# A change to a kernel

A Trainium2 kernel in raw Bass. Each change is traced through the code before it is run; then its result is given, and at the end why.

## The inputs

From the reference program:

~~~python
kernel_name = 'mk_seq_postln_d2_jaxref_r8_9af5e7'
~~~

The reference program's inputs, by name, type and shape:

~~~text
L0_attn_x: float32 [8, 256, 128]
L0_attn_Wq: float32 [128, 128]
L0_attn_Wk: float32 [128, 128]
L0_attn_Wv: float32 [128, 128]
L0_attn_Wo: float32 [128, 128]
L0_ffn_base_W: float32 [128, 128]
L0_ffn_base_b: float32 [128]
L0_ffn_shared_A: float32 [16, 128]
L0_ffn_shared_B: float32 [128, 16]
L0_ffn_routed_A: float32 [6, 16, 128]
L0_ffn_routed_B: float32 [6, 128, 16]
L0_ffn_router_W: float32 [6, 128]
L0_ffn_router_b: float32 [6]
L1_attn_w_qkv: float32 [384, 128]
L1_attn_w_conv1: float32 [128]
L1_ffn_w_gate: float32 [352, 128]
L1_ffn_w_up: float32 [352, 128]
L1_ffn_w_down: float32 [128, 352]
~~~

## The kernel

This version passes the check below. Parts that the changes do not touch are left out, as marked.

~~~python
from contextlib import ExitStack
import concourse.bass as bass
from concourse import mybir
F32 = mybir.dt.float32
I32 = mybir.dt.int32
ALU = mybir.AluOpType
ACT = mybir.ActivationFunctionType
AX_X = mybir.AxisListType.X
P = 128
MM = 512
FP4_BLOCK = 16
FP4_TOP = 6.0
MAGIC = float(2 ** 22)
MAGIC_FLOOR = 1.25 * MAGIC
TIE_DOWN = 1.0 - 2.0 ** -22
RSQRT_BITS = float(0x5F1FFFF9)
RSQRT_K, RSQRT_M = 0.703952253, 2.38924456
LN_EPS = 1e-5
def seq_layers(nc: bass.Bass, x_in, Wq, Wk, Wv, Wo, base_W, base_b, shared_A, shared_B, routed_A, routed_B,
               router_W, router_b, w_qkv, w_conv1, w_gate, w_up, w_down, out):
    B, S, D = x_in.shape
    TB = S // P
    NT = B * TB
    HEADS = 16
    HD = D // HEADS
    E, R, _ = routed_A.shape
    ER = E * R
    INNER = w_gate.shape[0]
    NB_X = D // FP4_BLOCK
    NB_H = INNER // FP4_BLOCK
    CH = [P, P, INNER - 2 * P]
    HALF_B, HALF_T = B // 2, NT // 2
    HALVES = 2
    QT = MM // D
    NQ = NT // QT
    UNITS = B
    assert D == P and TB == 2 and NT == 16 and E * R == 96 and QT == 4
    with ExitStack() as ctx:
        def sb(name, shape, dt=F32):
            return ctx.enter_context(nc.sbuf_tensor(name, shape, dt))
        def sem(name):
            return ctx.enter_context(nc.semaphore(name))
        psum = ctx.enter_context(nc.psum_tensor("psum", [P, 8, MM], F32))
        bank = [psum[:, i, :] for i in range(8)]
        ident = sb("ident", [P, P])
        cent = sb("cent", [P, P])
# ... lines 47 to 58 left out
        wagent = sb("wagent", [P, D]); wk2T = sb("wk2T", [P, D]); wv2C = sb("wv2C", [P, D])
# ... lines 60 to 64 left out
        attn = sb("attn", [P, B, D]); av_T = sb("av_T", [P, B, D]); mix = sb("mix", [P, B, D])
        junk = sb("junk", [P, 2 * QT, D])
        ss = sb("ss", [P, 4, NT]); var = sb("var", [P, 4, NT])
        rs = sb("rs", [P, 4, NT]); rs_a = sb("rs_a", [P, NT]); rs_b = sb("rs_b", [P, NT])
        lg = sb("lg", [P, NT, E]); lmax = sb("lmax", [P, NT]); le = sb("le", [P, NT, E]); ld_ = sb("ldiff", [P, NT, E])
        beat = sb("beat", [P, NT, E, E - 1]); rank = sb("rank", [P, NT, E]); top = sb("top", [P, NT, E])
        lsum = sb("lsum", [P, NT]); tsum = sb("tsum", [P, NT]); den = sb("den", [P, NT]); rden = sb("rden", [P, NT])
        gatew = sb("gatew", [P, NT, E]); hw = sb("hw", [P, NT, ER]); hwT = sb("hwT", [ER + 1, NT, P])
        agent = sb("agent", [P, NT]); agx = sb("agx", [P, HALVES, HALF_B]); krow = sb("krow", [HALF_B, HALVES, D]); kmax = sb("kmax", [HALF_B, HALVES])
# ... lines 74 to 77 left out
        prod = sb("prod", [P, NT, D])
# ... lines 79 to 83 left out
        GX = QT * D
# ... lines 85 to 88 left out
        HN = TB * INNER
        NBU = TB * NB_H
# ... lines 91 to 94 left out
        y4, x4 = x1T, x0
        y_bank = ((bank[2], bank[3], bank[6], bank[7]), (bank[4], bank[5], bank[2], bank[3]))
        chain_bank = (bank[4], bank[7])
        RS_READY = {(2, 3): 1, (3, 0): 2, (3, 1): 3, (3, 2): 4}
        names = ("rs ld_x0 ld_x1 ld_attn ld_gate ld_down ld_ffn ld_rb ld_agent ident_z ident cent mask pads ones "
                 "dve_step "
                 "w1_ps w1_sb w2_ps w2a_sb w2b_ps w2_sb w3_ps w3_sb wgu_n wgu_R wgu_c wgu_q wgu_ps wgu_sb wd_n wd_R wd_c wd_q wd_ps wd_sb "
                 "gram_ps gram_sb x0T_ps x0T_sb gq_ps gq_sb z_ps z_read zd ze attn avT_ps avT_sb mix_ps mix "
                 "y1_ps ss1 rs12 x1 x1_act x1T_ps x1T_sb hr_ps lg lge hw hwT_ps hwT_sb y2_ps ss2 x2 x2_act warm "
                 "agent agx_ps agx krow_ps krow_m krow_e kprob kT_ps kT vq_ps sc srow_ps srow_m srow_e sprob "
                 "sT_ps sT ux_ps ux vb_ps y3 ss3 x3 x3_act "
                 "x_n x_R x_c x_q x_q_first xqT_ps xqT_sb gu_ps sil h h_n h_R h_c h_q h_q_last hqT_ps hqT_sb y4_ps y4 ss4 x4 x4_last stored").split()
        s = {n: sem("s_" + n) for n in names}
        block = ctx.enter_context(nc.Block())
        def tok(ap):
            return ap.rearrange("b (p j) d -> p b j d", j=TB)
        @block.sync
        def _(sp):
            for k in range(HALVES):
# ... lines 114 to 116 left out
                if k == 0:
                    for i, w in enumerate((w_gate, w_up)):
                        sp.dma_start(wgu[:, 3 * i:3 * i + 2, :],
                                     w[0:2 * P, :].rearrange("(c p) d -> p c d", p=P)).then_inc(s["ld_gate"], 16)
                        sp.dma_start(wgu[0:CH[2], 3 * i + 2, :], w[2 * P:INNER, :]).then_inc(s["ld_gate"], 16)
            sp.dma_start(wbase[:, :], base_W).then_inc(s["ld_ffn"], 16)
            sp.dma_start(wsa[:, :], shared_A).then_inc(s["ld_ffn"], 16)
            sp.dma_start(wsb[:, :], shared_B).then_inc(s["ld_ffn"], 16)
# ... lines 125 to 137 left out
        def _(pool):
            pool.memset(ident[:, :], 0.0).then_inc(s["ident_z"], 1)
            pool.wait_ge(s["ident_z"], 1)
            pool.affine_select(out=ident[:, :], in_=ident[:, :], compare_op=ALU.not_equal, fill=1.0, base=0,
                               pattern=[[-1, P]], channel_multiplier=1).then_inc(s["ident"], 1)
            pool.wait_ge(s["ident"], 1)
            pool.tensor_scalar(cent[:, :], ident[:, :], 1.0, -1.0 / D, ALU.mult, ALU.add).then_inc(s["cent"], 1)
            pool.wait_ge(s["cent"], 1)
            pool.memset(wgu[CH[2]:P, 2:6:3, :], 0.0).then_inc(s["pads"], 1)
            pool.wait_ge(s["pads"], 1)
            pool.memset(head_mask[:, :], 1.0).then_inc(s["mask"], 1)
            pool.wait_ge(s["mask"], 1)
            pool.affine_select(out=head_mask[:, :], in_=head_mask[:, :], compare_op=ALU.is_ge, fill=0.0, base=0,
                               pattern=[[-HD, HEADS], [0, HD]], channel_multiplier=1).then_inc(s["mask"], 1)
            pool.wait_ge(s["mask"], 2)
            pool.affine_select(out=head_mask[:, :], in_=head_mask[:, :], compare_op=ALU.is_ge, fill=0.0, base=HD - 1,
                               pattern=[[HD, HEADS], [0, HD]], channel_multiplier=-1).then_inc(s["mask"], 1)
            pool.dma_start(rbias[:, :], router_b.rearrange("(a e) -> a e", a=1).to_broadcast([P, E])).then_inc(s["ld_rb"], 16)
            pool.wait_ge(s["mask"], 3)
            pool.memset(hwT[ER:ER + 1, :, :], 1.0).then_inc(s["ones"], 1)
            def blocks(ap):
                return ap.rearrange("p (b k) -> p b k", k=FP4_BLOCK)
            def fp4_value(q, scale, dst, done):
                pool.tensor_tensor(blocks(dst), blocks(q), scale.unsqueeze(2).to_broadcast([P, scale.shape[1], FP4_BLOCK]),
                                   ALU.mult).then_inc(s[done], 1)
            pool.wait_ge(s["ones"], 1)
            pool.wait_ge(s["wgu_c"], 1)
            fp4_value(w_n[:, 0:6 * D], w_s[:, 0:nbw], w_q[:, 0:6 * D], "wgu_q")
            pool.wait_ge(s["wd_c"], 1)
            pool.wait_ge(s["wgu_q"], 1)
            fp4_value(w_n[:, 6 * D:], w_s[:, nbw:], w_q[:, 6 * D:], "wd_q")
            before = [("wd_q", 1)]
            def input_value(g):
                n = QT * NB_X
                pool.wait_ge(s["x_c"], g + 1)
                pool.wait_ge(s[before[0][0]], before[0][1])
                fp4_value(x_n[:, g * GX:(g + 1) * GX], x_s[:, g * n:(g + 1) * n], x_q[:, g * GX:(g + 1) * GX], "x_q")
                before[0] = ("x_q", g)
            def hidden_value(u):
                i = u % 2
                pool.wait_ge(s["h_c"], u + 1)
                pool.wait_ge(s[before[0][0]], before[0][1])
                if u >= 2:
                    pool.wait_ge(s["hqT_ps"], TB * (u - 1))
                fp4_value(h_n[:, i, :], h_s[:, i, :], h_q[:, i, :], "h_q")
                before[0] = ("h_q", u + 1)
            input_value(1)
            for k in range(UNITS):
                if k in (2, 4):
                    input_value(k // 2 + 1)
                if k:
                    hidden_value(k - 1)
        WARM_PRODUCTS = {"agent sums A": 4, "key softmax A": 8, "score rows A": 2,
                         "score softmax B": 12, "token sums B": 2, "last units": 4, "last products": 2, "start": 6}
        @block.tensor
        def _(pe):
            def cols(b, n, w=D):
                return b[:, n * w:(n + 1) * w]
            def transposes(b, src, q):
                for i in range(QT):
                    m = pe.transpose(cols(b, i), src[:, q * QT + i, :], ident[:, :])
                return m
            def attn_weights():
                pe.wait_ge(s["ident"], 1)
                pe.wait_ge(s["ld_attn"], 64)
                pe.transpose(cols(bank[7], 0), wq[:, :], ident[:, :])
                pe.transpose(cols(bank[7], 1), wk[:, :], ident[:, :])
                pe.wait_ge(s["cent"], 1)
                pe.matmul(cols(bank[7], 2), wo[:, :], cent[:, :], start=True, stop=True).then_inc(s["w1_ps"], 1)
            def keep_warm(where, spare):
                for _ in range(WARM_PRODUCTS[where]):
                    pe.matmul(spare[:, 0:P], ident[:, :], ident[:, :], start=True, stop=True)
            def grams(k):
                pe.wait_ge(s[f"ld_x{k}"], 16)
                for i in range(HALF_B):
                    t = (k * HALF_B + i) * TB
                    for j in range(TB):
                        m = pe.matmul(cols(bank[k], i), x0[:, t + j, :], x0[:, t + j, :], start=(j == 0), stop=(j == TB - 1))
                m.then_inc(s["gram_ps"], 1)
            def x0_transposes(q):
                if q == 0:
                    pe.wait_ge(s["ident"], 1)
                if q >= 2:
                    pe.wait_ge(s["x0T_sb"], q - 1)
                transposes(bank[2 + q % 2], x0, q).then_inc(s["x0T_ps"], 1)
            def gram_q(k):
                pe.wait_ge(s["gram_sb"], k + 1)
                pe.wait_ge(s["w1_sb"], 1)
                for i in range(HALF_B):
                    m = pe.matmul(cols(bank[4 + k], i), gram[:, k * HALF_B + i, :], wqT[:, :], start=True, stop=True)
                m.then_inc(s["gq_ps"], 1)
            def scores(k):
                pe.wait_ge(s["gq_sb"], k + 1)
                b0 = k * HALF_B
                pe.matmul(bank[6 + k][:, :], wkT[:, :], gq[:, b0:b0 + HALF_B, :].rearrange("p b d -> p (b d)"),
                          start=True, stop=True).then_inc(s["z_ps"], 1)
# ... lines 234 to 241 left out
            def ffn_weights_end():
                pe.wait_ge(s["w2a_sb"], 1)
                pe.matmul(bank[3][:, 0:D], wsa[:, :], wsbC[:, :], start=False, stop=True).then_inc(s["w2b_ps"], 1)
            def attn_values(k):
                pe.wait_ge(s["attn"], k + 1)
                for i in range(HALF_B):
                    m = pe.matmul(cols(bank[k], i), attn[:, k * HALF_B + i, :], wv[:, :], start=True, stop=True)
                m.then_inc(s["avT_ps"], 1)
            def attn_map(k):
                pe.wait_ge(s["avT_sb"], k + 1)
                for i in range(HALF_B):
                    m = pe.matmul(cols(bank[4 + k], i), av_T[:, k * HALF_B + i, :], woC[:, :], start=True, stop=True)
                m.then_inc(s["mix_ps"], 1)
# ... lines 255 to 272 left out
            def experts_in(k):
                for q in (2 * k, 2 * k + 1):
                    pe.wait_ge(s["x1T_sb"], q + 1)
                    for i in range(QT):
                        m = pe.matmul(cols(y_bank[0][q], i, ER + E), x1T[:, q * QT + i, :], wraT[:, :], start=True, stop=True)
                    m.then_inc(s["hr_ps"], 1)
# ... lines 279 to 303 left out
            def agent_weights():
                pe.wait_ge(s["ld_agent"], 32)
                pe.wait_ge(s["mix"], 2)
                pe.matmul(bank[5][:, 0:D], wconv[:, :].to_broadcast([P, P]), wqkv[:, 0, :], start=True, stop=True)
                pe.transpose(bank[5][:, D:2 * D], wqkv[:, 1, :], ident[:, :])
                pe.matmul(bank[5][:, 2 * D:3 * D], wqkv[:, 2, :], cent[:, :], start=True, stop=True).then_inc(s["w3_ps"], 1)
# ... lines 310 to 316 left out
            def down_weights():
                pe.wait_ge(s["wd_q"], 1)
                for c in range(3):
                    m = pe.matmul(bank[5][0:CH[c], c * D:(c + 1) * D], w_q[:, 6 * D + c * P:6 * D + c * P + CH[c]], cent[:, :],
                                  start=True, stop=True)
                m.then_inc(s["wd_ps"], 1)
            def of(k):
                return range(k * HALF_T, (k + 1) * HALF_T)
# ... lines 325 to 332 left out
            def key_row(k):
                pe.wait_ge(s["agx"], k + 1)
                pe.matmul(chain_bank[k][0:HALF_B, 0:D], agx[:, k, :], wk2T[:, :], start=True, stop=True).then_inc(s["krow_ps"], 1)
            def key_column(k):
                pe.wait_ge(s["kprob"], k + 1)
                pe.transpose(chain_bank[k][:, 0:HALF_B], kprob[:, k, :], ident[0:HALF_B, 0:HALF_B]).then_inc(s["kT_ps"], 1)
            def value_query(k):
                pe.wait_ge(s["kT"], k + 1)
                for b in range(HALF_B):
                    m = pe.matmul(cols(chain_bank[k], b), kT[:, k, b:b + 1].to_broadcast([P, P]), wqkv[:, 2, :], start=True, stop=True)
                m.then_inc(s["vq_ps"], 1)
            def score_rows(k):
                pe.wait_ge(s["sc"], k + 1)
                for j in range(TB):
                    m = pe.transpose(chain_bank[k][0:HALF_B, j * P:(j + 1) * P], sc[:, k, j:HALF_T:TB], ident[:, :])
                m.then_inc(s["srow_ps"], 1)
            def score_columns(k):
                pe.wait_ge(s["sprob"], k + 1)
                for j in range(TB):
                    m = pe.transpose(chain_bank[k][:, j * HALF_B:(j + 1) * HALF_B], sprob[:, k, j, :], ident[0:HALF_B, 0:HALF_B])
                m.then_inc(s["sT_ps"], 1)
            def token_sums(k):
                pe.wait_ge(s["sT"], k + 1)
                for t in of(k):
                    b = t // TB % HALF_B
                    m = pe.matmul(chain_bank[k][:, b:b + 1], x2[:, t, :], sT[:, k, t % TB, b:b + 1], start=(t % TB == 0), stop=(t % TB == TB - 1))
                m.then_inc(s["ux_ps"], 1)
            def values(k):
                pe.wait_ge(s["ux"], k + 1)
                for b in range(HALF_B):
                    m = pe.matmul(cols(chain_bank[k], b), ux[:, k, b:b + 1].to_broadcast([P, P]), wv2C[:, :], start=True, stop=True)
                m.then_inc(s["vb_ps"], 1)
# ... lines 365 to 484 left out
        def _(act):
            for w, d in ((Wq, wq), (Wk, wk), (Wv, wv), (Wo, wo)):
                act.dma_start(d[:, :], w).then_inc(s["ld_attn"], 16)
            def copy(o, i, done):
                act.activation(o, i, ACT.Copy).then_inc(s[done], 1)
            def flat(t, lo, n):
                return t[:, lo:lo + n, :].rearrange("p t d -> p (t d)")
            def gram_copy(k):
                act.wait_ge(s["gram_ps"], k + 1)
                copy(flat(gram, k * HALF_B, HALF_B), bank[k], "gram_sb")
            def x0T_copy(q):
                act.wait_ge(s["x0T_ps"], q + 1)
                copy(flat(x0T, q * QT, QT), bank[2 + q % 2], "x0T_sb")
            def gq_copy(k):
                act.wait_ge(s["gq_ps"], k + 1)
                copy(flat(gq, k * HALF_B, HALF_B), bank[4 + k], "gq_sb")
            def heads_exp(k):
                act.wait_ge(s["zd"], k + 1)
                b0 = k * HALF_B
                act.activation(zc[:, b0:b0 + HALF_B, :], zc[:, b0:b0 + HALF_B, :], ACT.Exp,
                               scale=float(HD) ** -0.5).then_inc(s["ze"], 1)
            def avT_copy(k):
                act.wait_ge(s["avT_ps"], k + 1)
                copy(flat(av_T, k * HALF_B, HALF_B), bank[k], "avT_sb")
            def squares(layer, q, y_of, ready, done, free=None):
                act.wait_ge(s[ready], q + 1)
                if free:
                    act.wait_ge(s[free[0]], free[1])
                for i in range(QT):
                    t = q * QT + i
                    m = act.activation(junk[:, q % 2 * QT + i, :], y_of(t), ACT.Square, accum_out=ss[:, layer, t:t + 1])
                m.then_inc(s[done], 1)
            def first_squares(q):
                squares(0, q, lambda t: y_tile(0, t), "y1_ps", "ss1", (None, None, ("ss1", 1), ("ss1", 2))[q])
            def second_squares(q):
                squares(1, q, lambda t: y_tile(1, t), "y2_ps", "ss2", (("ss1", 3), ("ss1", 4), ("ss2", 1), ("ss2", 2))[q])
            def third_squares(q):
                squares(2, q, lambda t: y3[:, t, :], "y3", "ss3", (("ss2", 3), ("ss2", 4), ("ss3", 1), ("ss3", 2))[q])
            def odd_rows(layer, k):
                act.wait_ge(s["rs12"], 2 * layer + k + 1)
                for t in range((2 * k + 1) * QT, (2 * k + 2) * QT):
                    m = act.activation((x1, x2)[layer][:, t, :], y_tile(layer, t), ACT.Copy, scale=rs[:, layer, t:t + 1])
                m.then_inc(s[("x1_act", "x2_act")[layer]], 1)
            def y_tile(layer, t):
                return y_bank[layer][t // QT][:, (t % QT) * D:(t % QT + 1) * D]
            def x1T_copy(q):
                act.wait_ge(s["x1T_ps"], q + 1)
                copy(flat(x1T, q * QT, QT), bank[q % 2], "x1T_sb")
            def router_exp(k):
                act.wait_ge(s["lg"], k + 1)
                t0 = k * HALF_T
                act.activation(le[:, t0:t0 + HALF_T, :], ld_[:, t0:t0 + HALF_T, :], ACT.Exp).then_inc(s["lge"], 1)
            def hwT_copy(q):
                act.wait_ge(s["hwT_ps"], q + 1)
                copy(hwT[0:ER, q * QT:(q + 1) * QT, :].rearrange("p t d -> p (t d)"), bank[q % 2][0:ER, :], "hwT_sb")
            def small(k, ready, o, i, done):
                act.wait_ge(s[ready], k + 1)
                copy(o, i, done)
            def agx_copy(k):
                small(k, "agx_ps", agx[:, k, :], chain_bank[k][:, 0:HALF_B], "agx")
            def key_exp(k):
                act.wait_ge(s["krow_m"], k + 1)
                act.activation(krow[:, k, :], chain_bank[k][0:HALF_B, 0:D], ACT.Exp, bias=kmax[:, k:k + 1], scale=float(D) ** -0.5,
                               accum_out=ksum[:, k:k + 1]).then_inc(s["krow_e"], 1)
            def kT_copy(k):
                small(k, "kT_ps", kT[:, k, :], chain_bank[k][:, 0:HALF_B], "kT")
            def score_exp(k):
                act.wait_ge(s["srow_m"], k + 1)
                act.activation(srow[:, k, :], chain_bank[k][0:HALF_B, 0:TB * P], ACT.Exp, bias=smax[:, k:k + 1],
                               accum_out=ssum[:, k:k + 1]).then_inc(s["srow_e"], 1)
            def sT_copy(k):
                small(k, "sT_ps", sT[:, k, :, :].rearrange("p j b -> p (j b)"), chain_bank[k][:, 0:TB * HALF_B], "sT")
            def ux_copy(k):
                small(k, "ux_ps", ux[:, k, :], chain_bank[k][:, 0:HALF_B], "ux")
            def normalise(layer, q):
                y, x, done = {2: (y3, x3, "x3_act"), 3: (y4, x4, "x4")}[layer]
                act.wait_ge(s["rs"], RS_READY[layer, q])
                for i in range(QT):
                    t = q * QT + i
                    m = act.activation(x[:, t, :], y[:, t, :], ACT.Copy, scale=rs[:, layer, t:t + 1])
                m.then_inc(s[done], 1)
            def input_abs(g):
                act.wait_ge(s["x_n"], g + 1)
                act.activation(x_R[:, g * GX:(g + 1) * GX], x_n[:, g * GX:(g + 1) * GX], ACT.Abs, scale=MAGIC).then_inc(s["x_R"], 1)
            def input_T(g):
                act.wait_ge(s["xqT_ps"], g + 1)
                copy(flat(xqT, g * QT, QT), bank[4], "xqT_sb")
            def silu(u):
                if u >= 2:
                    act.wait_ge(s["h"], TB * (u - 1))
                for j in range(TB):
                    act.wait_ge(s["gu_ps"], TB * u + j + 1)
                    act.activation(sil[:, u % 2, j * INNER:(j + 1) * INNER], bank[2 * j][:, 0:INNER], ACT.Silu).then_inc(s["sil"], 1)
            def h_abs(u):
                act.wait_ge(s["h_n"], u + 1)
                act.activation(h_R[:, u % 2, :], h_n[:, u % 2, :], ACT.Abs, scale=MAGIC).then_inc(s["h_R"], 1)
# ... lines 581 to 587 left out
            def y4_squares(u):
                act.wait_ge(s["y4"], u + 1)
                if u >= QT:
                    act.wait_ge(s["ss4"], u - QT + 1)
                elif u == 0:
                    act.wait_ge(s["ss3"], NQ)
                for j in range(TB):
                    t = u * TB + j
                    m = act.activation(junk[:, t % (2 * QT), :], y4[:, t, :], ACT.Square, accum_out=ss[:, 3, t:t + 1])
                m.then_inc(s["ss4"], 1)
# ... lines 598 to 679 left out
            for k in range(UNITS + 3):
# ... lines 681 to 689 left out
                    input_T(k // 2 + 1)
                if k == 1:
                    normalise(2, 3)
                if 3 <= k < UNITS + 2:
                    y4_squares(k - 3)
                if k in (1, 3):
                    input_abs(k // 2 + 2)
# ... lines 697 to 701 left out
        def _(dve):
            steps = [0]
            def link(ins):
                steps[0] += 1
                ins.then_inc(s["dve_step"], 1)
                dve.wait_ge(s["dve_step"], steps[0])
            def mark(ins):
                steps[0] += 1
                ins.then_inc(s["dve_step"], 1)
                return steps[0]
            def after(step):
                dve.wait_ge(s["dve_step"], step)
            def blocks(ap):
                return ap.rearrange("p (b k) -> p b k", k=FP4_BLOCK)
            def each(ap):
                return ap.unsqueeze(2).to_broadcast([ap.shape[0], ap.shape[1], FP4_BLOCK])
            def fp4_scale(src, amax, scale, inv):
                link(dve.tensor_reduce(amax, blocks(src), AX_X, ALU.max, apply_absolute_value=True))
                link(dve.tensor_scalar(scale, amax, 1.0 / FP4_TOP, 1e-12, ALU.mult, ALU.max))
                link(dve.reciprocal(inv, scale))
            def fp4_norm(src, inv, dst, done):
                dve.scalar_tensor_tensor(out=blocks(dst), in0=blocks(src), scalar=TIE_DOWN, in1=each(inv),
                                         op0=ALU.mult, op1=ALU.mult).then_inc(s[done], 1)
            def fp4_sum(a, n, t):
                link(dve.scalar_tensor_tensor(out=t, in0=a, scalar=MAGIC_FLOOR, in1=n, op0=ALU.max, op1=ALU.add))
            def fp4_code(a, t, q, done):
                dve.scalar_tensor_tensor(out=q, in0=a, scalar=MAGIC_FLOOR, in1=t, op0=ALU.max, op1=ALU.subtract).then_inc(s[done], 1)
            def fp4_value(q, scale, dst, done):
                dve.tensor_tensor(blocks(dst), blocks(q), each(scale), ALU.mult).then_inc(s[done], 1)
            def rsqrt_step(i, layer, t0, n):
                v, y, a, b = var[:, layer, t0:t0 + n], rs[:, layer, t0:t0 + n], rs_a[:, t0:t0 + n], rs_b[:, t0:t0 + n]
                if i == 0:
                    return dve.tensor_scalar(v, ss[:, layer, t0:t0 + n], 1.0 / D, LN_EPS, ALU.mult, ALU.add)
                if i == 1:
                    return dve.tensor_scalar(y.bitcast(I32), v.bitcast(I32), -0.5, RSQRT_BITS, ALU.mult, ALU.add)
                k, m = ((-RSQRT_K, RSQRT_K * RSQRT_M), (-0.5, 1.5))[(i - 2) // 3]
                if i in (2, 5):
                    return dve.scalar_tensor_tensor(out=a, in0=y, scalar=k, in1=y, op0=ALU.mult, op1=ALU.mult)
                if i in (3, 6):
                    return dve.tensor_tensor(b, a, v, ALU.mult)
                return dve.scalar_tensor_tensor(out=y, in0=b, scalar=m, in1=y, op0=ALU.add, op1=ALU.mult)
            def rsqrt(layer, t0, n, done=None):
                for i in range(7):
                    link(rsqrt_step(i, layer, t0, n))
                if done:
                    rsqrt_step(7, layer, t0, n).then_inc(s[done], 1)
                else:
                    link(rsqrt_step(7, layer, t0, n))
            def over_features(ap):
                return ap.unsqueeze(2).to_broadcast([P, ap.shape[1], D])
            def tiles(b):
                return b[:, :].rearrange("p (t d) -> p t d", d=D)
            def normalise(layer, q, src, dst, done):
                dve.tensor_tensor(dst[:, q * QT:(q + 1) * QT, :], src, over_features(rs[:, layer, q * QT:(q + 1) * QT]),
                                  ALU.mult).then_inc(s[done], 1)
            WN = 6 * D
            wgu_f = wgu[:, :, :].rearrange("p c d -> p (c d)")
            def gate_up_first():
                dve.wait_ge(s["ld_gate"], 64)
                dve.wait_ge(s["pads"], 1)
                fp4_scale(wgu_f, w_am[:, 0:nbw], w_s[:, 0:nbw], w_r[:, 0:nbw])
                fp4_norm(wgu_f, w_r[:, 0:nbw], w_n[:, 0:WN], "wgu_n")
            def gate_up_sum():
                dve.wait_ge(s["wgu_R"], 1)
                fp4_sum(w_R[:, 0:WN], w_n[:, 0:WN], w_t[:, 0:WN])
            def gate_up_code():
                fp4_code(w_R[:, 0:WN], w_t[:, 0:WN], w_n[:, 0:WN], "wgu_c")
            def down_first():
                dve.wait_ge(s["ld_down"], 16)
                fp4_scale(wdn[:, :], w_am[:, nbw:], w_s[:, nbw:], w_r[:, nbw:])
                fp4_norm(wdn[:, :], w_r[:, nbw:], w_n[:, WN:], "wd_n")
            def down_second():
                dve.wait_ge(s["wd_R"], 1)
                fp4_sum(w_R[:, WN:], w_n[:, WN:], w_t[:, WN:])
                fp4_code(w_R[:, WN:], w_t[:, WN:], w_n[:, WN:], "wd_c")
            def heads(k):
                b0 = k * HALF_B
                zs = zm[:, b0:b0 + HALF_B, :]
                zck = zc[:, b0:b0 + HALF_B, :]
                dve.wait_ge(s["z_ps"], k + 1)
                if k == 0:
                    dve.wait_ge(s["mask"], 3)
                mk = head_mask[:, :].unsqueeze(1).to_broadcast([P, HALF_B, D])
                dve.tensor_tensor(zs, tiles(bank[6 + k]), mk, ALU.mult).then_inc(s["z_read"], 1)
                dve.wait_ge(s["z_read"], k + 1)
                link(dve.tensor_reduce(zck, zs.rearrange("p b (h i) -> p b i h", i=HD), AX_X, ALU.add))
                link(dve.tensor_reduce(zmax[:, b0:b0 + HALF_B], zck, AX_X, ALU.max))
                dve.tensor_tensor(zck, zck, zmax[:, b0:b0 + HALF_B].unsqueeze(2).to_broadcast([P, HALF_B, HD]),
                                  ALU.subtract).then_inc(s["zd"], 1)
            def heads_end(k):
# ... lines 792 to 797 left out
                dve.tensor_tensor(attn[:, b0:b0 + HALF_B, :].rearrange("p b (h i) -> p b h i", i=HD),
                                  zck.unsqueeze(2).to_broadcast([P, HALF_B, HEADS, HD]),
                                  head_mask[:, :].rearrange("p (h i) -> p h i", i=HD).unsqueeze(1).to_broadcast([P, HALF_B, HEADS, HD]),
                                  ALU.mult).then_inc(s["attn"], 1)
            def attn_map(k):
                b0 = k * HALF_B
                dve.wait_ge(s["mix_ps"], k + 1)
                dve.wait_ge(s["cent"], 1)
                dve.tensor_tensor(mix[:, b0:b0 + HALF_B, :], tiles(bank[4 + k]),
                                  cent[:, :].unsqueeze(1).to_broadcast([P, HALF_B, D]), ALU.add).then_inc(s["mix"], 1)
            def dot(a, b, out, sum_):
                return dve.scalar_tensor_tensor(out=out, in0=a, scalar=1.0, in1=b, op0=ALU.mult, op1=ALU.mult, accum_out=sum_)
            def norm_spread(layer, k):
                dve.wait_ge(s[("ss1", "ss2")[layer]], 2 * k + 2)
                rsqrt(layer, k * HALF_T, HALF_T, "rs12")
                dve.wait_ge(s["rs12"], 2 * layer + k + 1)
                if layer == 1:
                    half = slice(k * HALF_T, (k + 1) * HALF_T)
                    dve.tensor_tensor(agent[:, half], araw[:, half], rs[:, 1, half], ALU.mult).then_inc(s["agent"], 1)
            def even_rows(layer, k):
                q = 2 * k
                normalise(layer, q, tiles(y_bank[layer][q]), (x1, x2)[layer], ("x1", "x2")[layer])
            def router(k):
                t0 = k * HALF_T
                L = lg[:, t0:t0 + HALF_T, :]
                dve.wait_ge(s["ld_rb"], 16)
                def hr(q, lo, n):
                    return y_bank[0][q][:, 0:QT * (ER + E)].rearrange("p (t w) -> p t w", w=ER + E)[:, :, lo:lo + n]
                for q in (2 * k, 2 * k + 1):
                    dve.wait_ge(s["hr_ps"], q + 1)
                    link(dve.tensor_tensor(lg[:, q * QT:(q + 1) * QT, :], hr(q, ER, E),
                                           rbias[:, :].unsqueeze(1).to_broadcast([P, QT, E]), ALU.add))
# ... lines 830 to 848 left out
                for q in (2 * k, 2 * k + 1):
                    g = slice(q * QT, (q + 1) * QT)
                    dve.tensor_tensor(hw[:, g, :].rearrange("p t (e r) -> p t e r", r=R),
                                      hr(q, 0, ER).rearrange("p t (e r) -> p t e r", r=R),
                                      gatew[:, g, :].unsqueeze(3).to_broadcast([P, QT, E, R]), ALU.mult).then_inc(s["hw"], 1)
            def agent_dots(k):
                if k == 0:
                    dve.wait_ge(s["w3_sb"], 1)
                for q in (2 * k, 2 * k + 1):
                    dve.wait_ge(s["ss2"], q + 1)
                    for t in range(q * QT, (q + 1) * QT):
                        dot(tiles(y_bank[1][q])[:, t % QT, :], wagent[:, :], prod[:, t, :], araw[:, t:t + 1])
            def token_scores(k):
                dve.wait_ge(s["x2_act"], k + 1)
                dve.wait_ge(s["vq_ps"], k + 1)
                for t in range(k * HALF_T, (k + 1) * HALF_T):
                    i = t % HALF_T
                    m = dot(tiles(chain_bank[k])[:, i // TB, :], x2[:, t, :], prod[:, t, :], sc[:, k, i:i + 1])
                m.then_inc(s["sc"], 1)
            def key_max(k):
                dve.wait_ge(s["krow_ps"], k + 1)
                link(dve.tensor_reduce(kmax[:, k:k + 1], chain_bank[k][0:HALF_B, 0:D], AX_X, ALU.max))
                dve.tensor_scalar(kmax[:, k:k + 1], kmax[:, k:k + 1], -float(D) ** -0.5, None, ALU.mult).then_inc(s["krow_m"], 1)
            def key_prob(k):
                dve.wait_ge(s["krow_e"], k + 1)
                link(dve.reciprocal(krec[:, k:k + 1], ksum[:, k:k + 1]))
                dve.tensor_scalar(kprob[:, k, :], krow[:, k, :], krec[:, k:k + 1], None, ALU.mult).then_inc(s["kprob"], 1)
            def score_max(k):
                dve.wait_ge(s["srow_ps"], k + 1)
                dve.tensor_reduce(smax[:, k:k + 1], chain_bank[k][0:HALF_B, 0:TB * P], AX_X, ALU.max, negate=True).then_inc(s["srow_m"], 1)
            def score_prob(k):
                dve.wait_ge(s["srow_e"], k + 1)
                link(dve.reciprocal(srec[:, k:k + 1], ssum[:, k:k + 1]))
                dve.tensor_scalar(sprob[:, k, :, :].rearrange("b j p -> b (j p)"), srow[:, k, :], srec[:, k:k + 1], None, ALU.mult).then_inc(s["sprob"], 1)
            def agent_out(k):
                dve.wait_ge(s["vb_ps"], k + 1)
                for q in (2 * k, 2 * k + 1):
                    b0 = 2 * (q % 2)
                    dve.tensor_tensor(y3[:, q * QT:(q + 1) * QT, :].rearrange("p (b j) d -> p b j d", j=TB),
                                      tiles(chain_bank[k])[:, b0:b0 + 2, :].unsqueeze(2).to_broadcast([P, 2, TB, D]),
                                      x2[:, q * QT:(q + 1) * QT, :].rearrange("p (b j) d -> p b j d", j=TB),
                                      ALU.add).then_inc(s["y3"], 1)
            def xf(t, g):
                return t[:, g * GX:(g + 1) * GX]
            def input_first(g):
                src = x3[:, g * QT:(g + 1) * QT, :].rearrange("p t d -> p (t d)")
                n = QT * NB_X
                dve.wait_ge(s["x3"] if g < 3 else s["x3_act"], g + 1 if g < 3 else 1)
                fp4_scale(src, x_am[:, g * n:(g + 1) * n], x_s[:, g * n:(g + 1) * n], x_r[:, g * n:(g + 1) * n])
                fp4_norm(src, x_r[:, g * n:(g + 1) * n], xf(x_n, g), "x_n")
            def input_second(g):
                n = QT * NB_X
                dve.wait_ge(s["x_R"], g + 1)
                if g:
                    dve.wait_ge(s["x_c"], g)
                fp4_sum(xf(x_R, g), xf(x_n, g), x_t[:, :])
                fp4_code(xf(x_R, g), x_t[:, :], xf(x_n, g), "x_c")
            def hidden_mult(u):
                i = u % 2
                for j in range(TB):
                    tile = slice(j * INNER, (j + 1) * INNER)
                    dve.wait_ge(s["sil"], TB * u + j + 1)
                    dve.tensor_tensor(h[:, i, tile], sil[:, i, tile], bank[2 * j + 1][:, 0:INNER], ALU.mult).then_inc(s["h"], 1)
            def hidden_max(u):
                i = u % 2
                dve.wait_ge(s["h"], TB * (u + 1))
                return mark(dve.tensor_reduce(h_am[:, i, :], blocks(h[:, i, :]), AX_X, ALU.max, apply_absolute_value=True))
            def hidden_scale(u, maxima):
                i = u % 2
                if u >= 2:
                    dve.wait_ge(s["h_q"], u - 1)
                after(maxima)
                return mark(dve.tensor_scalar(h_s[:, i, :], h_am[:, i, :], 1.0 / FP4_TOP, 1e-12, ALU.mult, ALU.max))
            def hidden_inverse(u, scales):
                i = u % 2
                after(scales)
                return mark(dve.reciprocal(h_r[:, i, :], h_s[:, i, :]))
            def hidden_norm(u, inverses):
                i = u % 2
                after(inverses)
                fp4_norm(h[:, i, :], h_r[:, i, :], h_n[:, i, :], "h_n")
            def hidden_sum(u):
                i = u % 2
                dve.wait_ge(s["h_R"], u + 1)
                if u:
                    dve.wait_ge(s["h_c"], u)
                return mark(dve.scalar_tensor_tensor(out=h_t[:, :], in0=h_R[:, i, :], scalar=MAGIC_FLOOR, in1=h_n[:, i, :], op0=ALU.max, op1=ALU.add))
            def hidden_code(u, sums):
                i = u % 2
                after(sums)
                fp4_code(h_R[:, i, :], h_t[:, :], h_n[:, i, :], "h_c")
            def result(u):
                dve.wait_ge(s["y4_ps"], u + 1)
                dve.tensor_tensor(y4[:, u * TB:(u + 1) * TB, :], tiles(bank[7])[:, 0:TB, :], x3[:, u * TB:(u + 1) * TB, :],
                                  ALU.add).then_inc(s["y4"], 1)
            def spread(layer, squares, q0, n, done="rs"):
                dve.wait_ge(s[squares], (q0 + n) * (2 if layer == 3 else 1))
                rsqrt(layer, q0 * QT, n * QT, done)
            chain_at = [0]
            def spread_step(i, layer, t0, n, squares, count):
                if i == 0:
                    dve.wait_ge(s[squares], count)
                else:
                    after(chain_at[0])
                if i < 7:
                    chain_at[0] = mark(rsqrt_step(i, layer, t0, n))
                else:
                    rsqrt_step(i, layer, t0, n).then_inc(s["rs"], 1)
            def input_value_first():
                input_second(0)
                dve.wait_ge(s["x_c"], 1)
                fp4_value(xf(x_n, 0), x_s[:, 0:QT * NB_X], xf(x_q, 0), "x_q_first")
            def norm_input(q):
                spread(2, "ss3", q, 1, None)
                normalise(2, q, y3[:, q * QT:(q + 1) * QT, :], x3, "x3")
            gate_up_first()
            heads(0)
# ... lines 966 to 1001 left out
            input_first(1)
            agent_out(1)
            for k in range(UNITS + 3):
                chain = {0: None, 1: (2, 2 * QT, 2 * QT, "ss3", 4), 5: (3, 0, QT, "ss4", 2), 7: (3, QT, QT, "ss4", 4)}.get(k)
                if k < UNITS:
                    hidden_mult(k)
                if chain:
                    spread_step(0, *chain)
                if k < UNITS:
                    maxima = hidden_max(k)
                if k in (2, 4):
                    input_first(k // 2 + 1)
                if chain:
                    spread_step(1, *chain)
                if 1 <= k <= UNITS:
                    sums = hidden_sum(k - 1)
                if chain:
                    spread_step(2, *chain)
                if k < UNITS:
                    scales = hidden_scale(k, maxima)
                if chain:
                    spread_step(3, *chain)
                if k >= 3:
                    result(k - 3)
                if k in (0, 2, 4):
                    input_second(k // 2 + 1)
                if chain:
                    spread_step(4, *chain)
                if k < UNITS:
                    inverses = hidden_inverse(k, scales)
                if chain:
                    spread_step(5, *chain)
                if 1 <= k <= UNITS:
                    hidden_code(k - 1, sums)
                if chain:
                    spread_step(6, *chain)
                if k < UNITS:
                    hidden_norm(k, inverses)
                if chain:
                    spread_step(7, *chain)
                if k == UNITS:
                    i = (UNITS - 1) % 2
                    dve.wait_ge(s["h_c"], UNITS)
                    dve.wait_ge(s["hqT_ps"], TB * (UNITS - 2))
                    fp4_value(h_n[:, i, :], h_s[:, i, :], h_q[:, i, :], "h_q_last")
                if k == 1:
                    dve.wait_ge(s["rs"], 1)
                    normalise(2, 2, y3[:, 2 * QT:3 * QT, :], x3, "x3")
                if k == 9:
                    spread(3, "ss4", 2, 1)
            dve.wait_ge(s["y4"], UNITS)
            for t in range(NT - TB, NT):
                m = dot(y4[:, t, :], y4[:, t, :], prod[:, t, :], ss[:, 3, t:t + 1])
            link(m)
            dve.wait_ge(s["ss4"], UNITS - 1)
            rsqrt(3, 3 * QT, QT)
            normalise(3, 3, y4[:, 3 * QT:, :], x4, "x4_last")
_INS = ['L0_attn_x', 'L0_attn_Wq', 'L0_attn_Wk', 'L0_attn_Wv', 'L0_attn_Wo', 'L0_ffn_base_W', 'L0_ffn_base_b',
        'L0_ffn_shared_A', 'L0_ffn_shared_B', 'L0_ffn_routed_A', 'L0_ffn_routed_B', 'L0_ffn_router_W',
        'L0_ffn_router_b', 'L1_attn_w_qkv', 'L1_attn_w_conv1', 'L1_ffn_w_gate', 'L1_ffn_w_up', 'L1_ffn_w_down']
def kernel(**inputs):
# ... lines 1063 to 1068 left out
    for name in _INS:
        a = _np.ascontiguousarray(inputs[name])
        arrays[f"in_{name}"] = a
        args.append(nc.dram_tensor(f"in_{name}", a.shape, _mybir.dt.from_np(a.dtype), kind="ExternalInput").ap())
    x = arrays["in_L0_attn_x"]
    args.append(nc.dram_tensor("out_0", x.shape, _mybir.dt.from_np(x.dtype), kind="ExternalOutput").ap())
# ... lines 1075 to 1078 left out
~~~

## The check

Each version is built for the chip and then run in the instruction-level simulator with its race detector on. The run must end, and the outputs must be finite and agree with the reference within bounds. A version can fail by a data race, a semaphore race, a deadlock, NaN or inf, wrong values, a read of memory that it has not written, or a refusal by the build. The simulator fills memory that was never written with NaN and refuses most reads of bytes that still belong to an earlier tile.

## Change 1, to the kernel above

~~~diff
--- before.py
+++ after.py
@@ -13,8 +13,6 @@
 MAGIC = float(2 ** 22)
 MAGIC_FLOOR = 1.25 * MAGIC
 TIE_DOWN = 1.0 - 2.0 ** -22
-RSQRT_BITS = float(0x5F1FFFF9)
-RSQRT_K, RSQRT_M = 0.703952253, 2.38924456
 LN_EPS = 1e-5
 def seq_layers(nc: bass.Bass, x_in, Wq, Wk, Wv, Wo, base_W, base_b, shared_A, shared_B, routed_A, routed_B,
                router_W, router_b, w_qkv, w_conv1, w_gate, w_up, w_down, out):
@@ -65,7 +63,7 @@
         attn = sb("attn", [P, B, D]); av_T = sb("av_T", [P, B, D]); mix = sb("mix", [P, B, D])
         junk = sb("junk", [P, 2 * QT, D])
         ss = sb("ss", [P, 4, NT]); var = sb("var", [P, 4, NT])
-        rs = sb("rs", [P, 4, NT]); rs_a = sb("rs_a", [P, NT]); rs_b = sb("rs_b", [P, NT])
+        rs = sb("rs", [P, 4, NT]); minus_half = sb("minus_half", [P, NT])
         lg = sb("lg", [P, NT, E]); lmax = sb("lmax", [P, NT]); le = sb("le", [P, NT, E]); ld_ = sb("ldiff", [P, NT, E])
         beat = sb("beat", [P, NT, E, E - 1]); rank = sb("rank", [P, NT, E]); top = sb("top", [P, NT, E])
         lsum = sb("lsum", [P, NT]); tsum = sb("tsum", [P, NT]); den = sb("den", [P, NT]); rden = sb("rden", [P, NT])
@@ -95,12 +93,13 @@
         y4, x4 = x1T, x0
         y_bank = ((bank[2], bank[3], bank[6], bank[7]), (bank[4], bank[5], bank[2], bank[3]))
         chain_bank = (bank[4], bank[7])
-        RS_READY = {(2, 3): 1, (3, 0): 2, (3, 1): 3, (3, 2): 4}
-        names = ("rs ld_x0 ld_x1 ld_attn ld_gate ld_down ld_ffn ld_rb ld_agent ident_z ident cent mask pads ones "
+        RS_AT = {(0, 0): 1, (0, 1): 2, (1, 0): 3, (1, 1): 4, (2, 0): 5, (2, 1): 6, (2, 2): 7, (2, 3): 7,
+                 (3, 0): 8, (3, 1): 9, (3, 2): 10, (3, 3): 11}
+        names = ("rs var half ld_x0 ld_x1 ld_attn ld_gate ld_down ld_ffn ld_rb ld_agent ident_z ident cent mask pads ones "
                  "dve_step "
                  "w1_ps w1_sb w2_ps w2a_sb w2b_ps w2_sb w3_ps w3_sb wgu_n wgu_R wgu_c wgu_q wgu_ps wgu_sb wd_n wd_R wd_c wd_q wd_ps wd_sb "
                  "gram_ps gram_sb x0T_ps x0T_sb gq_ps gq_sb z_ps z_read zd ze attn avT_ps avT_sb mix_ps mix "
-                 "y1_ps ss1 rs12 x1 x1_act x1T_ps x1T_sb hr_ps lg lge hw hwT_ps hwT_sb y2_ps ss2 x2 x2_act warm "
+                 "y1_ps ss1 x1 x1_act x1T_ps x1T_sb hr_ps lg lge hw hwT_ps hwT_sb y2_ps ss2 x2 x2_act warm "
                  "agent agx_ps agx krow_ps krow_m krow_e kprob kT_ps kT vq_ps sc srow_ps srow_m srow_e sprob "
                  "sT_ps sT ux_ps ux vb_ps y3 ss3 x3 x3_act "
                  "x_n x_R x_c x_q x_q_first xqT_ps xqT_sb gu_ps sil h h_n h_R h_c h_q h_q_last hqT_ps hqT_sb y4_ps y4 ss4 x4 x4_last stored").split()
@@ -153,6 +152,8 @@
             pool.affine_select(out=head_mask[:, :], in_=head_mask[:, :], compare_op=ALU.is_ge, fill=0.0, base=HD - 1,
                                pattern=[[HD, HEADS], [0, HD]], channel_multiplier=-1).then_inc(s["mask"], 1)
             pool.dma_start(rbias[:, :], router_b.rearrange("(a e) -> a e", a=1).to_broadcast([P, E])).then_inc(s["ld_rb"], 16)
+            pool.memset(minus_half[:, :], -0.5).then_inc(s["half"], 1)
+            pool.wait_ge(s["half"], 1)
             pool.wait_ge(s["mask"], 3)
             pool.memset(hwT[ER:ER + 1, :, :], 1.0).then_inc(s["ones"], 1)
             def blocks(ap):
@@ -163,6 +164,18 @@
             pool.wait_ge(s["ones"], 1)
             pool.wait_ge(s["wgu_c"], 1)
             fp4_value(w_n[:, 0:6 * D], w_s[:, 0:nbw], w_q[:, 0:6 * D], "wgu_q")
+            variances = [0]
+            def inverse_root(layer, t0, n, squares, count):
+                v = var[:, layer, t0:t0 + n]
+                variances[0] += 1
+                pool.wait_ge(s[squares], count)
+                pool.tensor_scalar(v, ss[:, layer, t0:t0 + n], 1.0 / D, LN_EPS, ALU.mult, ALU.add).then_inc(s["var"], 1)
+                pool.wait_ge(s["var"], variances[0])
+                pool.tensor_tensor(rs[:, layer, t0:t0 + n], v, minus_half[:, 0:n], ALU.pow).then_inc(s["rs"], 1)
+            inverse_root(0, 0, HALF_T, "ss1", 2)
+            inverse_root(0, HALF_T, HALF_T, "ss1", 4)
+            inverse_root(1, 0, HALF_T, "ss2", 2)
+            inverse_root(1, HALF_T, HALF_T, "ss2", 4)
             pool.wait_ge(s["wd_c"], 1)
             pool.wait_ge(s["wgu_q"], 1)
             fp4_value(w_n[:, 6 * D:], w_s[:, nbw:], w_q[:, 6 * D:], "wd_q")
@@ -181,12 +194,19 @@
                     pool.wait_ge(s["hqT_ps"], TB * (u - 1))
                 fp4_value(h_n[:, i, :], h_s[:, i, :], h_q[:, i, :], "h_q")
                 before[0] = ("h_q", u + 1)
+            inverse_root(2, 0, QT, "ss3", 1)
+            inverse_root(2, QT, QT, "ss3", 2)
             input_value(1)
+            inverse_root(2, 2 * QT, 2 * QT, "ss3", 4)
             for k in range(UNITS):
                 if k in (2, 4):
                     input_value(k // 2 + 1)
                 if k:
                     hidden_value(k - 1)
+                if k in (5, 7):
+                    inverse_root(3, (k - 5) // 2 * QT, QT, "ss4", k - 3)
+            inverse_root(3, 2 * QT, QT, "ss4", 6)
+            inverse_root(3, 3 * QT, QT, "ss4", 8)
         WARM_PRODUCTS = {"agent sums A": 4, "key softmax A": 8, "score rows A": 2,
                          "score softmax B": 12, "token sums B": 2, "last units": 4, "last products": 2, "start": 6}
         @block.tensor
@@ -521,7 +541,9 @@
             def third_squares(q):
                 squares(2, q, lambda t: y3[:, t, :], "y3", "ss3", (("ss2", 3), ("ss2", 4), ("ss3", 1), ("ss3", 2))[q])
             def odd_rows(layer, k):
-                act.wait_ge(s["rs12"], 2 * layer + k + 1)
+                act.wait_ge(s["rs"], RS_AT[layer, k])
+                if layer == 1:
+                    act.wait_ge(s["agent"], k + 1)
                 for t in range((2 * k + 1) * QT, (2 * k + 2) * QT):
                     m = act.activation((x1, x2)[layer][:, t, :], y_tile(layer, t), ACT.Copy, scale=rs[:, layer, t:t + 1])
                 m.then_inc(s[("x1_act", "x2_act")[layer]], 1)
@@ -558,7 +580,7 @@
                 small(k, "ux_ps", ux[:, k, :], chain_bank[k][:, 0:HALF_B], "ux")
             def normalise(layer, q):
                 y, x, done = {2: (y3, x3, "x3_act"), 3: (y4, x4, "x4")}[layer]
-                act.wait_ge(s["rs"], RS_READY[layer, q])
+                act.wait_ge(s["rs"], RS_AT[layer, q])
                 for i in range(QT):
                     t = q * QT + i
                     m = act.activation(x[:, t, :], y[:, t, :], ACT.Copy, scale=rs[:, layer, t:t + 1])
@@ -690,7 +712,7 @@
                     input_T(k // 2 + 1)
                 if k == 1:
                     normalise(2, 3)
-                if 3 <= k < UNITS + 2:
+                if 3 <= k:
                     y4_squares(k - 3)
                 if k in (1, 3):
                     input_abs(k // 2 + 2)
@@ -728,25 +750,6 @@
                 dve.scalar_tensor_tensor(out=q, in0=a, scalar=MAGIC_FLOOR, in1=t, op0=ALU.max, op1=ALU.subtract).then_inc(s[done], 1)
             def fp4_value(q, scale, dst, done):
                 dve.tensor_tensor(blocks(dst), blocks(q), each(scale), ALU.mult).then_inc(s[done], 1)
-            def rsqrt_step(i, layer, t0, n):
-                v, y, a, b = var[:, layer, t0:t0 + n], rs[:, layer, t0:t0 + n], rs_a[:, t0:t0 + n], rs_b[:, t0:t0 + n]
-                if i == 0:
-                    return dve.tensor_scalar(v, ss[:, layer, t0:t0 + n], 1.0 / D, LN_EPS, ALU.mult, ALU.add)
-                if i == 1:
-                    return dve.tensor_scalar(y.bitcast(I32), v.bitcast(I32), -0.5, RSQRT_BITS, ALU.mult, ALU.add)
-                k, m = ((-RSQRT_K, RSQRT_K * RSQRT_M), (-0.5, 1.5))[(i - 2) // 3]
-                if i in (2, 5):
-                    return dve.scalar_tensor_tensor(out=a, in0=y, scalar=k, in1=y, op0=ALU.mult, op1=ALU.mult)
-                if i in (3, 6):
-                    return dve.tensor_tensor(b, a, v, ALU.mult)
-                return dve.scalar_tensor_tensor(out=y, in0=b, scalar=m, in1=y, op0=ALU.add, op1=ALU.mult)
-            def rsqrt(layer, t0, n, done=None):
-                for i in range(7):
-                    link(rsqrt_step(i, layer, t0, n))
-                if done:
-                    rsqrt_step(7, layer, t0, n).then_inc(s[done], 1)
-                else:
-                    link(rsqrt_step(7, layer, t0, n))
             def over_features(ap):
                 return ap.unsqueeze(2).to_broadcast([P, ap.shape[1], D])
             def tiles(b):
@@ -808,9 +811,7 @@
             def dot(a, b, out, sum_):
                 return dve.scalar_tensor_tensor(out=out, in0=a, scalar=1.0, in1=b, op0=ALU.mult, op1=ALU.mult, accum_out=sum_)
             def norm_spread(layer, k):
-                dve.wait_ge(s[("ss1", "ss2")[layer]], 2 * k + 2)
-                rsqrt(layer, k * HALF_T, HALF_T, "rs12")
-                dve.wait_ge(s["rs12"], 2 * layer + k + 1)
+                dve.wait_ge(s["rs"], RS_AT[layer, k])
                 if layer == 1:
                     half = slice(k * HALF_T, (k + 1) * HALF_T)
                     dve.tensor_tensor(agent[:, half], araw[:, half], rs[:, 1, half], ALU.mult).then_inc(s["agent"], 1)
@@ -857,7 +858,8 @@
                 for q in (2 * k, 2 * k + 1):
                     dve.wait_ge(s["ss2"], q + 1)
                     for t in range(q * QT, (q + 1) * QT):
-                        dot(tiles(y_bank[1][q])[:, t % QT, :], wagent[:, :], prod[:, t, :], araw[:, t:t + 1])
+                        m = dot(tiles(y_bank[1][q])[:, t % QT, :], wagent[:, :], prod[:, t, :], araw[:, t:t + 1])
+                link(m)
             def token_scores(k):
                 dve.wait_ge(s["x2_act"], k + 1)
                 dve.wait_ge(s["vq_ps"], k + 1)
@@ -941,25 +943,12 @@
                 dve.wait_ge(s["y4_ps"], u + 1)
                 dve.tensor_tensor(y4[:, u * TB:(u + 1) * TB, :], tiles(bank[7])[:, 0:TB, :], x3[:, u * TB:(u + 1) * TB, :],
                                   ALU.add).then_inc(s["y4"], 1)
-            def spread(layer, squares, q0, n, done="rs"):
-                dve.wait_ge(s[squares], (q0 + n) * (2 if layer == 3 else 1))
-                rsqrt(layer, q0 * QT, n * QT, done)
-            chain_at = [0]
-            def spread_step(i, layer, t0, n, squares, count):
-                if i == 0:
-                    dve.wait_ge(s[squares], count)
-                else:
-                    after(chain_at[0])
-                if i < 7:
-                    chain_at[0] = mark(rsqrt_step(i, layer, t0, n))
-                else:
-                    rsqrt_step(i, layer, t0, n).then_inc(s["rs"], 1)
             def input_value_first():
                 input_second(0)
                 dve.wait_ge(s["x_c"], 1)
                 fp4_value(xf(x_n, 0), x_s[:, 0:QT * NB_X], xf(x_q, 0), "x_q_first")
             def norm_input(q):
-                spread(2, "ss3", q, 1, None)
+                dve.wait_ge(s["rs"], RS_AT[2, q])
                 normalise(2, q, y3[:, q * QT:(q + 1) * QT, :], x3, "x3")
             gate_up_first()
             heads(0)
@@ -1002,59 +991,35 @@
             input_first(1)
             agent_out(1)
             for k in range(UNITS + 3):
-                chain = {0: None, 1: (2, 2 * QT, 2 * QT, "ss3", 4), 5: (3, 0, QT, "ss4", 2), 7: (3, QT, QT, "ss4", 4)}.get(k)
                 if k < UNITS:
                     hidden_mult(k)
-                if chain:
-                    spread_step(0, *chain)
                 if k < UNITS:
                     maxima = hidden_max(k)
                 if k in (2, 4):
                     input_first(k // 2 + 1)
-                if chain:
-                    spread_step(1, *chain)
                 if 1 <= k <= UNITS:
                     sums = hidden_sum(k - 1)
-                if chain:
-                    spread_step(2, *chain)
                 if k < UNITS:
                     scales = hidden_scale(k, maxima)
-                if chain:
-                    spread_step(3, *chain)
                 if k >= 3:
                     result(k - 3)
                 if k in (0, 2, 4):
                     input_second(k // 2 + 1)
-                if chain:
-                    spread_step(4, *chain)
                 if k < UNITS:
                     inverses = hidden_inverse(k, scales)
-                if chain:
-                    spread_step(5, *chain)
                 if 1 <= k <= UNITS:
                     hidden_code(k - 1, sums)
-                if chain:
-                    spread_step(6, *chain)
                 if k < UNITS:
                     hidden_norm(k, inverses)
-                if chain:
-                    spread_step(7, *chain)
                 if k == UNITS:
                     i = (UNITS - 1) % 2
                     dve.wait_ge(s["h_c"], UNITS)
                     dve.wait_ge(s["hqT_ps"], TB * (UNITS - 2))
                     fp4_value(h_n[:, i, :], h_s[:, i, :], h_q[:, i, :], "h_q_last")
                 if k == 1:
-                    dve.wait_ge(s["rs"], 1)
+                    dve.wait_ge(s["rs"], RS_AT[2, 2])
                     normalise(2, 2, y3[:, 2 * QT:3 * QT, :], x3, "x3")
-                if k == 9:
-                    spread(3, "ss4", 2, 1)
-            dve.wait_ge(s["y4"], UNITS)
-            for t in range(NT - TB, NT):
-                m = dot(y4[:, t, :], y4[:, t, :], prod[:, t, :], ss[:, 3, t:t + 1])
-            link(m)
-            dve.wait_ge(s["ss4"], UNITS - 1)
-            rsqrt(3, 3 * QT, QT)
+            dve.wait_ge(s["rs"], RS_AT[3, 3])
             normalise(3, 3, y4[:, 3 * QT:, :], x4, "x4_last")
 _INS = ['L0_attn_x', 'L0_attn_Wq', 'L0_attn_Wk', 'L0_attn_Wv', 'L0_attn_Wo', 'L0_ffn_base_W', 'L0_ffn_base_b',
         'L0_ffn_shared_A', 'L0_ffn_shared_B', 'L0_ffn_routed_A', 'L0_ffn_routed_B', 'L0_ffn_router_W',
~~~

### Trace

1. The hunks in order.
 - Constants `RSQRT_BITS`, `RSQRT_K` and `RSQRT_M` go.
 - `rs_a` and `rs_b` go; `minus_half` [P, 16] comes.
 - `RS_READY` becomes `RS_AT`; semaphores `var` and `half` are added, `rs12` is dropped.
 - Pool memsets `minus_half`, and gains eleven `inverse_root` calls that write `var` and `rs`.
 - ACT: `odd_rows` waits on `rs` and, for layer 1, `agent`; `normalise` uses `RS_AT`; `y4_squares` also runs at k = 10.
 - DVE: `rsqrt_step`, `rsqrt`, `spread` and `spread_step` go; `norm_spread`, `norm_input`, the k == 1 normalise and the last normalise wait on `rs`; `agent_dots` gains `link(m)`; the final `dot` loop into `ss[:, 3]` goes.

2. New names. `minus_half` is written by `pool.memset(minus_half[:, :], -0.5).then_inc(s["half"], 1)`, and Pool then waits `half` >= 1 before any `inverse_root`. All of [P, 16] is filled; reads are `minus_half[:, 0:n]` with n = 8 or 4. `var` is a tensor and also a key of `s`, so the two do not clash. SBUF loses 64 bytes per partition on balance, and the semaphore count rises by one net. Closed.

3. Operand legality. `pool.tensor_scalar(v, ss..., 1.0 / D, LN_EPS, mult, add)` has the form of the existing `cent` instruction. `pool.tensor_tensor(rs, v, minus_half, ALU.pow)` has three SBUF fp32 operands of shape [128, n], so the ban on GpSimd touching PSUM is respected. Whether `pow` is accepted in this form is not stated by the Trainium skill. The base is a mean square plus 1e-5, strictly positive, so the power yields neither NaN nor inf. This leaves a residual risk of a refusal and no printed fault.

4. Do the `RS_AT` numbers match the Pool order? The calls are: layer 0 first half 1, second half 2; layer 1 halves 3 and 4; layer 2 q = 0 is 5, q = 1 is 6, q = 2 and 3 together 7; layer 3 is 8 at k = 5, 9 at k = 7, then 10 and 11. The table says 1, 2, 3, 4, 5, 6, 7, 7, 8, 9, 10, 11. At k = 5, `(k - 5) // 2 * QT` is 0 and the count is 2; at k = 7 the offset is 4 and the count 4. `ss4` rises once per unit of two tiles, so counts 2, 4, 6, 8 cover tiles 0-3, 4-7, 8-11, 12-15. They agree.

5. Pool read after write. `var` is incremented by the tensor_scalar and Pool waits `variances[0]`, which is 1 through 11, before the pow. The Trainium skill's GPSIMD page warns that successive Pool instructions are not a barrier between cores; the wait supplies the order, and each core works on its own 16 partitions anyway. Can a later `rs` increment overtake an earlier one? Each core takes instructions in order and an instruction completes when all eight finish, so pow N completes no later than pow N+1. Only Pool increments `rs` and `var`. No mixed increments result.

6. `ss` producers. Layers 0 to 2: `squares` puts the increment on the fourth activation of group q, so `ss1` >= 2 covers tiles 0-7 and `ss3` >= 1 covers tiles 0-3. ScalarE's queue is strict FIFO. Layer 3: `if 3 <= k` with range 11 gives u = 0..7. For u = 7, `junk` slots are 14 % 8 = 6 and 7, last used by u = 3, and `act.wait_ge(s["ss4"], 4)` covers that. Tiles 14 and 15 now come from ACT alone, so the deleted DVE dots leave no hole and no double write.

7. Waits that left with the rsqrt chain. Its links also ordered the `araw` accumulators before `agent = araw * rs`. Is `araw` now read stale? The vector page warns that a same-engine read after write needs a semaphore. `link(m)` sits after both q loops, on the last dot of eight, and DVE waits for it; earlier dots on that in-order engine are done by then. Ordered.

8. PSUM banks. In layer 1 DVE's `agent_dots` reads `y_bank[1][2k+1]`, which ACT's `odd_rows(1, k)` reads too. Formerly `rs12` came from DVE after those dots. Now `rs` = 3 can arrive while dots run: could ACT and DVE collide on bank 5? `act.wait_ge(s["agent"], k + 1)` waits for an instruction behind `link(m)`, so the dots have ended. In the other direction DVE waits `ss2` >= q + 1 before reading each bank. In layer 0, `even_rows` reads bank 2 or 6 after `rs`, which follows `ss1` 2 or 4, so ACT's squares there are finished; `odd_rows` uses banks 3 and 7, different from those. No overlap.

9. Other readers moved from a DVE signal to a Pool one. `norm_input(q)` reads `y3`, written by DVE: y3 to ACT squares (`ss3`) to Pool (`rs`) to DVE is a complete chain. ACT `normalise(2, 3)` reads y3 tiles after ACT itself waited `y3` >= 4. For layer 3, ACT waited `y4` in `y4_squares`. DVE's last normalise waits `rs` >= 11, after `ss4` >= 8, which follows `y4` >= 8; that replaces the deleted `dve.wait_ge(s["y4"], UNITS)`.

10. Can Pool's single queue block itself? Middle trip: after DVE trip 0's `input_second(1)` raises `x_c` to 2, `input_value(1)` runs, then rs 7 needs `ss3` >= 4. That count needs `agent_out(1)`, which precedes the DVE loop. DVE first needs rs 7 at the end of trip 1, and ACT needs it in its k = 1 trip. Before that Pool needs only trip 0 work of DVE. Closed.

11. Late trips. Pool k = 5: `hidden_value(4)` needs `h_c` >= 5, from `hidden_code(4)` at DVE k = 5, and `hqT_ps` >= 6; then `ss4` >= 2 needs `result(1)` at DVE k = 4. The old signal stood at the end of DVE trip 5, behind that `hidden_code`, so its DVE dependencies are not lengthened. Pool k = 7: `h_c` >= 7 from DVE k = 7 and `ss4` >= 4 from ACT k = 6. Then `ss4` >= 6 comes at ACT k = 8, and 8 at ACT k = 10 after `result(7)` at DVE k = 10. DVE waits rs 11 only after its loop. No printed cycle.

12. Early Pool order. The layer 0 roots stand behind `wgu_c`, and `wd_q` behind rs 4. If DVE issued `gate_up_code` after its first `norm_spread`, or PE issued `down_weights` before the second-layer products, there would be a cycle; likewise if `down_second` came after `norm_input(0)`. Those call orders lie in left-out lines (DVE 966 to 1001, PE 365 to 484), so this stays an open risk. The printed calls show no such cycle.

13. Values. The approximate bit trick with two Newton steps becomes (mean square + eps) to the power -0.5, the same quantity and at least as close. The mean uses 1/D over the same squares.

14. Weighing. No printed line yields a race, stale read or unwritten byte. The riskiest new access is ACT's read of the layer 1 banks beside DVE's dots, closed by the `agent` wait together with `link(m)`. The remaining risks are acceptance of `pow` on Pool and the unseen positions of the weight steps against Pool's longer queue. The forecast is a pass.

Verdict before the run: it passes the check (chance of passing: 80 in 100).

### Result

The version passed the check. It also gave the right result on a Trainium2 chip.

## Why change 1 passed

A near version failed with a data race:

~~~text
RaceCondition: Single-core race (core 0)
READ(araw) without proper synchronization with prior op WRITE(araw) which is DVE instruction #77, but this READ is only synchronized with DVE instructions through #74.
Prior Instruction I-1264 : DVE TensorScalarPtr wait:S[s_ss2]>=1 out=[dt.float32@prod_set:[[2048, 128], [1, 128]], dt.float32@araw_set:[[16, 128], [1, 1]]] in=[dt.float32@psum_set+2048:[[4096, 128], [1, 128]], 1, dt.float32@wagent_set:[[128, 128], [1, 128]]] op0=AluOpType.mult reverse0=False op1=AluOpType.mult reverse1=False apply_transpose=False is_tensor_scalar_addr=False is_scalar_tensor_tensor=True is_tensor_tensor_scan=False negate_second_output=False 
[cut]
~~~

From that version to this one:

~~~diff
--- before.py
+++ after.py
@@ -543,4 +543,6 @@
             def odd_rows(layer, k):
                 act.wait_ge(s["rs"], RS_AT[layer, k])
+                if layer == 1:
+                    act.wait_ge(s["agent"], k + 1)
                 for t in range((2 * k + 1) * QT, (2 * k + 2) * QT):
                     m = act.activation((x1, x2)[layer][:, t, :], y_tile(layer, t), ACT.Copy, scale=rs[:, layer, t:t + 1])
@@ -857,5 +859,6 @@
                     dve.wait_ge(s["ss2"], q + 1)
                     for t in range(q * QT, (q + 1) * QT):
-                        dot(tiles(y_bank[1][q])[:, t % QT, :], wagent[:, :], prod[:, t, :], araw[:, t:t + 1])
+                        m = dot(tiles(y_bank[1][q])[:, t % QT, :], wagent[:, :], prod[:, t, :], araw[:, t:t + 1])
+                link(m)
             def token_scores(k):
                 dve.wait_ge(s["x2_act"], k + 1)
~~~

The change moves the inverse roots from DVE to Pool. In the kernel before it, `norm_spread` ran seven `link` calls on DVE between the `agent_dots` accumulators and `agent[:, half] = araw[:, half] * rs`, and those waits also covered the `araw` writes. With the chain gone, a wait on `rs` says that Pool has finished and passes on what Pool had waited for; Pool waits on `ss2`, which ACT raises after squares that wait for none of that half's dots, so `rs` carries nothing about those dots.

The near version lacks `link(m)`. Its message says so: the READ of `araw` is synchronized only through DVE instruction #74, while the WRITE is #77, and the prior instruction is a dot on `psum_set+2048` and `wagent_set` that waits `s_ss2`>=1. The vector page of the Trainium skill states the rule: the DRAIN does not make a same-engine read-after-write safe; a semaphore does. `link(m)` after both q loops supplies it for all eight accumulators.

The other differing hunk, `act.wait_ge(s["agent"], k + 1)`, guards another place: without it ACT's `odd_rows(1, k)` could read `y_bank[1][2 * k + 1]` while DVE's dots read that bank, since `rs` no longer comes from DVE behind the dots. The PSUM page makes two engines reading one bank and quadrant a collision. The message names only `araw`; the collision alone is not run.

The trace in hindsight. The forecast was right. Step 7 decided it: it asked who orders `araw` once the chain is gone and closed it with `link(m)`. Step 8 closed the bank pair with the `agent` wait.

Step 2's counts are right: "the semaphore count rises by one net" holds (`var` and `half` in, `rs12` out), and "SBUF loses 64 bytes per partition on balance" also holds, since two [P, 16] fp32 tensors go and one comes. 



The result settles step 3's doubt over `pow` on Pool and step 12's doubt, which rested on the left-out call order in the DVE and PE streams: no refusal and no deadlock, and the right result on a chip.

To carry over. When a chain of linked DVE instructions moves to another engine, list the earlier DVE writes and PSUM reads that its waits also covered, and check that each later reader has its own wait for them.
